# Adaptive-norm multi-head attention, then two windowed-attention and gated-MLP layers

A Trainium2 kernel in raw Bass, and a series of changes to it. Each change is traced through the code, then its result is given.

For each of two batch entries the kernel runs a 16-head attention block, taken two heads at a time, and then two layers of local attention over 16 windows of 128 tokens, each followed by a gated MLP. Every engine has its own instruction stream, and counting semaphores order them; `phase_end` adds a barrier between phases. In the attention phase `pe` passes values, row maxima, sums and output tiles to `dve` through a two-bank ring in `psum`, with `ring_full` counting items written and `ring_free` items released; the first head's maxima come from score tiles in all eight banks, under the same counts. In the local layers `pe` projects a window into banks 4 and 5, `act` squares it, `dve` and `pool` rotate and normalise it, and `pe` turns the result back into the same two banks. The stages for different windows overlap, and the waits inside a window are computed from a global window index.

## The inputs

The reference program's inputs, by name, type and shape:

~~~text
L0_attn_x: float32 [2, 2048, 256]
L0_attn_Wq: float32 [256, 1024]
L0_attn_bq: float32 [1024]
L0_attn_Wk: float32 [256, 1024]
L0_attn_bk: float32 [1024]
L0_attn_Wv: float32 [256, 1024]
L0_attn_bv: float32 [1024]
L0_attn_Wo: float32 [1024, 256]
L0_attn_bo: float32 [256]
L0_ffn_wqkv: float32 [2, 256, 1536]
L0_ffn_q_scale: float32 [2, 64]
L0_ffn_k_scale: float32 [2, 64]
L0_ffn_wo: float32 [2, 512, 256]
L0_ffn_ln_g: float32 [2, 256]
L0_ffn_ln_b: float32 [2, 256]
L0_ffn_w1: float32 [2, 256, 1364]
L0_ffn_b1: float32 [2, 1364]
L0_ffn_w2: float32 [2, 682, 256]
L0_ffn_b2: float32 [2, 256]
L0_c: float32 [2, 256]
L0_wmod: float32 [256, 1536]
~~~

## The kernel

This version passes the check below. Parts that the changes do not touch are left out, as marked.

~~~python
from contextlib import ExitStack
import numpy as np
import concourse.bass as bass
from concourse import mybir
F32 = mybir.dt.float32
F32R = mybir.dt.float32r
BF16 = mybir.dt.bfloat16
ALU = mybir.AluOpType
ACT = mybir.ActivationFunctionType
AX_X = mybir.AxisListType.X
P = 128
B, N, D = 2, 2048, 256
HALVES = D // P
T = 512
CHUNKS = N // T
EPS = 1e-5
HEADS, DH = 16, 64
PAIRS = HEADS // 2
KT = N // P
CP = CHUNKS // 2
STEPS = CP * KT
PRING = 4
SUM_DVE = (3, 7, 12)
SUM_POOL = tuple(k for k in range(KT) if k not in SUM_DVE)
JOIN = -1
POOL_SEQ = SUM_POOL[1:-1] + (JOIN,) + SUM_POOL[-1:]
POOL_OPS = len(POOL_SEQ)
DVE_OPS = len(SUM_DVE)
QK_ITEMS, V_ITEMS = CHUNKS, 4
V_TILES = KT // V_ITEMS
WO_ITEMS = CHUNKS * HALVES
RING_MAX = KT * CHUNKS
RING_PAIR = 2 * (RING_MAX + 1 + CP) + V_ITEMS + WO_ITEMS
RING_PRO = V_ITEMS + RING_MAX + 1
ATT_SCALE = 1.0 / np.sqrt(np.float32(DH))
LAYERS, LHEADS, WIN = 2, 8, 128
INNER = LHEADS * DH
LPAIRS = LHEADS // 2
WINDOWS = N // WIN
ITEMS = 2
IH = LHEADS // ITEMS
HID = int(D * 4 * 2 / 3)
HID_TILES = [(o, min(P, HID - o)) for o in range(0, HID, P)]
HT = len(HID_TILES)
HID_LAST = HID_TILES[-1][1]
HID_COLS = HID + HT * P
QK_SCALE = 8.0
MASKED = -1.0e30
# ... lines 49 to 71 left out
def adaln_block(nc, x, Wq, bq, Wk, bk, Wv, bv, Wo, bo, wqkv, q_scale, k_scale, wo, ln_g, ln_b, w1, b1, w2, b2,
            c_in, wmod, eye, rot, masks, out):
    ctx = ExitStack()
    with ctx, nc.allow_non_contiguous_dma(reason="small per-feature vectors, a feature a partition"):
        def sb(name, shape, dt=F32, at=ctx):
            return at.enter_context(nc.sbuf_tensor(name, shape, dt))
        def sem(name):
            return ctx.enter_context(nc.semaphore(name))
# ... lines 80 to 168 left out
        psum = ctx.enter_context(nc.psum_tensor("psum", [P, 8, T], F32))
        QK_B, V_B, OL_B, NORM_AT = 4, 6, 7, 3
        S_BANK, O_BANK, M_BANK = 0, 4, 6
# ... lines 172 to 204 left out
        GROUPS = STEPS // 2
        SUM0_GROUP = (KT + 5) // 2
        def max_places(outs):
            weight = [4] * (GROUPS - 1) + [0]
            weight[0] = 0
            weight[SUM0_GROUP + 1:SUM0_GROUP + 3] = [0, 2]
            for g in outs:
                weight[g] = 3
            return [-(-RING_MAX * sum(weight[:g + 1]) // sum(weight)) for g in range(GROUPS)]
# ... lines 214 to 243 left out
        IN_RING = ("max", "turn", "sum", "out", "proj_v")
# ... lines 245 to 254 left out
        FIRST, MIDDLE, LAST = 0, 1, 2
        PLAN = [pair_plan(True, False), pair_plan(False, False), pair_plan(False, True)]
        VALUES_READ = RING_PRO - WO_ITEMS - 1
        def place(which, hh, kind):
            return [r for k, _, r in PLAN[which][hh] if k == kind][-1]
        def head_index(b, hp, hh):
            return b * HEADS + hp * 2 + hh
        def ring_base(b, hp):
            return b * (RING_PAIR * PAIRS) + hp * RING_PAIR
        OFF_S, OFF_POOL, OFF_DVE, OFF_RING = STEPS, CP * POOL_OPS, CP * DVE_OPS, RING_PAIR
        def pool_used(kt):
            return 1 if kt == SUM_POOL[0] else POOL_SEQ.index(kt) + 1
        def phase_end(eng, b, phase):
            eng.drain().then_inc(bar, 1)
            eng.wait_ge(bar, b * (5 * PH) + 5 * (phase + 1))
            eng.sem_inc(bar_left, 1)
        LW_L = 16 * 10
        LW_B = LW_L * (1 + LAYERS)
        LN_B = CHUNKS * (2 + LAYERS)
        def ln_mean(pe, n, src):
            pe.wait_ge(ln_c, n + 1)
            for h in range(HALVES):
                mm = pe.matmul(psum[:, 0, :], ones_ln[:], src(h), start=(h == 0), stop=(h == HALVES - 1))
            mm.then_inc(ln_mu, 1)
        def ln_variance(pe, n, par):
            pe.wait_ge(ln_sq, n + 1)
            pe.wait_ge(ln_sd, n + 1)
            for h in range(HALVES):
                mm = pe.matmul(psum[:, 1, :], ones_ln[:], lns[par][:, h, :], start=(h == 0), stop=(h == HALVES - 1))
            mm.then_inc(ln_var, 1)
        def ln_square(act, n, par):
            act.wait_ge(ln_c, n + 2)
            act.wait_ge(ln_var, n + 1)
            act.activation(lns[par][:], lnc[par][:], ACT.Square).then_inc(ln_sq, 1)
        def ln_deviation(act, n, par):
            act.wait_ge(ln_var, n + 3)
            act.wait_ge(ln_done, n + 1)
            act.activation(lnr[par][:], psum[:, 1, :], ACT.Sqrt, bias=epst[:, 0:1]).then_inc(ln_sd, 1)
        def ln_centre(dve, n, par, src):
            dve.wait_ge(ln_mu, n + 1)
            dve.wait_ge(ln_done, n + 1)
            for h in range(HALVES):
                op = dve.tensor_tensor(lnc[par][:, h, :], src(h), psum[:, 0, :], ALU.subtract)
            op.then_inc(ln_c, 1)
        def ln_inverse(dve, n, par):
            dve.wait_ge(ln_sd, n + 2)
            dve.wait_ge(ln_sq, n + 1)
            dve.reciprocal(lnr[par][:], lnr[par][:]).then_inc(ln_r, 1)
        def ln_gain(dve, n, par, gain):
            dve.wait_ge(ln_r, n * 3 + 1)
            for h in range(HALVES):
                dve.scalar_tensor_tensor(lnc[par][:, h, :], lnc[par][:, h, :], gain(h), lnr[par][:],
                                         ALU.mult, ALU.mult).then_inc(ln_r, 1)
            dve.wait_ge(ln_r, n * 3 + 3)
        def ln_scale(dve, n, par, dst, gain, shift):
            ln_inverse(dve, n, par)
            ln_gain(dve, n, par, gain)
            for h in range(HALVES):
                op = dve.tensor_scalar(dst(h), lnc[par][:, h, :], shift(h), None, ALU.add)
            op.then_inc(ln_done, 1)
        def xt(c):
            return lambda h: xT[:, h, c * T:(c + 1) * T]
        def ln_pe(pe, n0):
            ln_mean(pe, n0, xt(0))
            for c in range(CHUNKS):
                if c + 1 < CHUNKS:
                    ln_mean(pe, n0 + c + 1, xt(c + 1))
                ln_variance(pe, n0 + c, c % 2)
        def ln_act(act, n0):
            ln_square(act, n0, 0)
            for c in range(CHUNKS):
                if c + 1 < CHUNKS:
                    ln_square(act, n0 + c + 1, (c + 1) % 2)
                ln_deviation(act, n0 + c, c % 2)
        def ln_dve(dve, n0, dst, gain, shift):
            ln_centre(dve, n0, 0, xt(0))
            for c in range(CHUNKS):
                if c + 1 < CHUNKS:
                    ln_centre(dve, n0 + c + 1, (c + 1) % 2, xt(c + 1))
                ln_scale(dve, n0 + c, c % 2, dst(c), gain, shift)
        def layer_index(b, l):
            return b * LAYERS + l
        def columns(t0, size, shifted=0):
            start = t0 + (1 - shifted)
            return slice(start, start + size) if isinstance(start, int) else bass.ds(start, size)
        def windows(eng, prologue, body):
            prologue()
            for par in range(2):
                body(0, par, par == 1, True, True)
            with eng.Fori(1, WINDOWS // 2 - 1) as i:
                for par in range(2):
                    body(i, par, True, True, True)
            for par in range(2):
                body(WINDOWS // 2 - 1, par, True, par == 0, False)
        def mlp(eng, prologue, chunk):
            prologue()
            with eng.Fori(0, CHUNKS // 2 - 1) as i:
                for par in range(2):
                    chunk(i, par, True)
            for par in range(2):
                chunk(CHUNKS // 2 - 1, par, par == 0)
        @block.sync
        def _(sp):
            for dst, src in ((identf[:], eye), (bo_t[:], bo.rearrange("(m p) -> p m", p=P)),
                             (bv_t[:], bv.rearrange("(m p) -> p m", p=P)),
                             (csil[:, 0, :], c_in[:, 0:P].rearrange("b p -> p b")),
                             (csil[:, 1, :], c_in[:, P:D].rearrange("b p -> p b")),
                             (wmod_sb, wmod.rearrange("(h p) n -> p h n", p=P)),
                             ):
                sp.dma_start(dst, src).then_inc(ld, 16)
            sp.dma_start(prob[0][:].rearrange("p (m n) -> p m n", n=D), Wo[0:4 * P, :].rearrange("(m p) n -> p m n", p=P)).then_inc(ld, 16)
            sp.dma_start(prob[1][:].rearrange("p (m n) -> p m n", n=D), Wo[4 * P:8 * P, :].rearrange("(m p) n -> p m n", p=P)).then_inc(ld, 16)
            sp.sem_inc(mrow, 16)
            with sp.Fori(0, B) as b:
                for t in range(KT):
                    if t >= 4:
                        sp.wait_ge(tp_full, b * KT + (t - 4) + 1)
                    sp.dma_start(tok[t % 4][:], x[bass.ds(b, 1), t * P:(t + 1) * P, :].rearrange("o p d -> (o p) d")).then_inc(x_in[t % 4], 16)
                phase_end(sp, b, PH_LOAD)
                phase_end(sp, b, PH_LN1)
                def load_head(hexpr, s):
                    cols = slice(hexpr * DH, hexpr * DH + DH) if isinstance(hexpr, int) else bass.ds(hexpr * DH, DH)
                    for w, lo in ((Wq, 0), (Wk, DH)):
                        sp.dma_start(wqk_h[s][:, :, lo:lo + DH], w[:, cols].rearrange("(h p) n -> p h n", p=P)).then_inc(w_in[s], 16)
                    sp.dma_start(bqk_h[s][0:DH, :], bq[cols].rearrange("(p o) -> p o", o=1)).then_inc(w_in[s], 16)
                    sp.dma_start(bqk_h[s][DH:P, :], bk[cols].rearrange("(p o) -> p o", o=1)).then_inc(w_in[s], 16)
                def load_wo(hp):
                    sp.dma_start(wo_p[:], Wo[bass.ds(hp * P, P), :]).then_inc(wo_in, 16)
                def load_wv(hp):
                    cols = slice(hp * P, hp * P + P) if isinstance(hp, int) else bass.ds(hp * P, P)
                    sp.dma_start(wv_p[:], Wv[:, cols].rearrange("(h p) n -> p h n", p=P)).then_inc(wv_in, 16)
                def store_max(b, hp, at, s):
                    sp.wait_ge(ring_free, OFF_RING + 2 + ring_base(b, hp) + at + 1)
                    sp.dma_start(qlm[s][DH:DH + 1, :].bitcast(F32).rearrange("o (t p) -> o t p", p=P),
                                 nmx[:].bitcast(F32)).then_inc(mrow, 16)
                def free_head(b, hp, hh):
                    sp.wait_ge(pj_dup, head_index(b, hp, hh) * QK_ITEMS + QK_ITEMS)
                    sp.wait_ge(pj_dve, head_index(b, hp, hh) * QK_ITEMS + QK_ITEMS)
                def pair(b, hp, which):
                    if which != LAST:
                        sp.wait_ge(ring_full, OFF_RING + ring_base(b, hp) + VALUES_READ)
                        load_wv(hp + 1)
                        for hh in range(2):
                            free_head(b, hp, hh)
                            load_head(hp * 2 + 2 + hh, hh)
                    if which != FIRST:
                        sp.wait_ge(ring_full, OFF_RING + ring_base(b, hp) + place(which, 0, "out") + 1)
                    load_wo(hp)
                    store_max(b, hp, place(which, 0, "turn"), 1)
# ... lines 404 to 417 left out
                def load_attention(l):
                    at_l = slice(l, l + 1) if isinstance(l, int) else bass.ds(l, 1)
                    sp.dma_start(rot_l[:], rot.rearrange("(w p) t d -> p w t d", p=P)).then_inc(lw_in, 16)
                    for h in range(HALVES):
                        sp.dma_start(wqkv_l[:, h, :], wqkv[at_l, h * P:(h + 1) * P, :].rearrange("o p n -> (o p) n")).then_inc(lw_in, 16)
                    sp.dma_start(wo_l[:], wo[at_l].rearrange("o (k p) n -> p (o k) n", p=P)).then_inc(lw_in, 16)
                    for j, v in ((0, q_scale), (2, k_scale)):
                        row = v[at_l, :]
                        sp.dma_start(scales[:, j, :], row.broadcast_to([P, DH])).then_inc(lw_in, 16)
                        for o in range(2):
                            sp.dma_start(scales[:, j + 1, o * 32:(o + 1) * 32], row[:, (1 - o) * 32:(2 - o) * 32].broadcast_to([P, 32])).then_inc(lw_in, 16)
                def load_mlp(l):
                    at_l = bass.ds(l, 1)
# ... lines 431 to 435 left out
                    for dst, src in ((vec_g, ln_g), (vec_b, ln_b), (vec_b2, b2)):
                        sp.dma_start(dst[:], src[at_l, :].rearrange("o (h p) -> p (o h)", p=P)).then_inc(l1_in, 16)
                    for j in range(2):
                        sp.dma_start(vec_b1[:, j, 0:HT - 1], b1[at_l, j * HID:j * HID + full].rearrange("o (k p) -> p (o k)", p=P)).then_inc(l1_in, 16)
# ... lines 440 to 455 left out
        def _(pool):
# ... lines 457 to 464 left out
            with pool.Fori(0, B) as b:
                phase_end(pool, b, PH_LOAD)
                phase_end(pool, b, PH_LN1)
                def head_sums(G):
                    for cp in range(CP):
                        for i, kt in enumerate(POOL_SEQ):
                            n = G * (CP * POOL_OPS) + OFF_POOL + cp * POOL_OPS + i
                            pool.wait_ge(pool_sum, n)
                            if kt == JOIN:
                                pool.wait_ge(dve_sum, G * (CP * DVE_OPS) + OFF_DVE + (cp + 1) * DVE_OPS)
                                pool.tensor_tensor(acc_p[cp][:], acc_p[cp][:], acc_d[cp][:], ALU.add).then_inc(pool_sum, 1)
                                continue
                            pool.wait_ge(exp_done, G * STEPS + cp * KT + kt + 1)
                            first = acc_p[cp] if i else prob[SUM_POOL[0] % PRING]
                            pool.tensor_tensor(acc_p[cp][:], first[:], prob[kt % PRING][:], ALU.add).then_inc(pool_sum, 1)
                with pool.Fori(0, PAIRS) as hp:
                    for hh in range(2):
                        head_sums(head_index(b, hp, hh))
                phase_end(pool, b, PH_ATT)
                phase_end(pool, b, PH_LN2)
                with pool.Fori(0, LAYERS) as l:
                    n0 = layer_index(b, l) * WINDOWS
                    def inverse_norm(n):
                        pool.wait_ge(ss_done, n * 2 + 2)
                        pool.tensor_tensor(rnorm[:], ssc[:], minus_half[:, 0:1].broadcast_to([P, 2 * LHEADS]), ALU.pow).then_inc(rn_done, 1)
                    def rotate_add(n):
                        pool.wait_ge(ru_done, n * 2 + 1)
                        pool.tensor_tensor(qk_u[:], qk_u[:], qk_w[:], ALU.add).then_inc(ru_done, 1)
                    def scale_probs(n, it):
                        pool.wait_ge(lrcp_done, n * ITEMS + it + 1)
                        hs = slice(it * IH, (it + 1) * IH)
                        pool.tensor_tensor(lp[:, hs, :], lp[:, hs, :], lrcp[:, hs].unsqueeze(2).broadcast_to([P, IH, 2 * WIN]), ALU.mult).then_inc(lp_done, 1)
                    def pool_prologue():
                        inverse_norm(n0)
                        rotate_add(n0)
                        inverse_norm(n0 + 1)
                        rotate_add(n0 + 1)
                    def pool_window(i, par, before, next1, next2):
                        n = n0 + i * 2 + par
                        scale_probs(n, 0)
                        scale_probs(n, 1)
                        if next2:
                            inverse_norm(n + 2)
                            rotate_add(n + 2)
                    windows(pool, pool_prologue, pool_window)
                    pool.wait_ge(w_hi, layer_index(b, l) * 2 + 1)
                    pool.tensor_tensor(w1_low[:, :, 0:2 * HID], w1_l[:, :, 0:2 * HID], w1_h[:, :, 0:2 * HID], ALU.subtract).then_inc(w_lo, 1)
                    pool.wait_ge(w_hi, layer_index(b, l) * 2 + 2)
                    pool.tensor_tensor(w2_low[:, 0:HT - 1, :], w2_l[:, 0:HT - 1, :], w2_h[:, 0:HT - 1, :], ALU.subtract).then_inc(w_lo, 1)
                    pool.wait_ge(w_lo, layer_index(b, l) * 3 + 2)
                    pool.tensor_tensor(w2_low[0:HID_LAST, HT - 1, :], w2_l[0:HID_LAST, HT - 1, :], w2_h[0:HID_LAST, HT - 1, :], ALU.subtract).then_inc(w_lo, 1)
                    phase_end(pool, b, PH_L0 + l * 2)
                    def gated_low(k, t, size):
                        pool.wait_ge(ug_hi, k + 1)
                        pool.wait_ge(ug_lo, k + 2)
                        pool.tensor_tensor(ug_l[t % 3][0:size, :], uf[t % 2][0:size, :], ug_h[t % 3][0:size, :], ALU.subtract).then_inc(ug_lo, 1)
# ... lines 521 to 526 left out
        def _(act):
# ... lines 528 to 531 left out
            with act.Fori(0, B) as b:
# ... lines 533 to 539 left out
                def project(G, s):
                    for i in range(QK_ITEMS):
                        cols = slice(i * T, (i + 1) * T)
                        ps = psum[:, S_BANK + i % 4, :]
                        act.wait_ge(pj_full, G * QK_ITEMS + i + 1)
                        act.activation(qhh[s][0:DH, cols], ps[0:DH], ACT.Identity, bias=bqk_h[s][0:DH, 0:1])
                        act.activation(klh[s][DH:P, cols], ps[DH:P], ACT.Identity, bias=bqk_h[s][DH:P, 0:1]).then_inc(pj_hi, 1)
                        act.wait_ge(pj_hi, G * QK_ITEMS + i + 1)
                        act.activation(qhh[s][DH:P, cols], qhh[s][0:DH, cols], ACT.Copy).then_inc(pj_dup, 1)
                def exps(G):
                    for t in range(STEPS):
# ... lines 551 to 571 left out
                with act.Fori(0, LAYERS) as l:
                    n0 = layer_index(b, l) * WINDOWS
                    def square(n):
                        act.wait_ge(qk_full, n + 1)
                        act.activation(qk_sq[:], psum[:, QK_B:QK_B + 2, :].rearrange("p a n -> p (a n)"), ACT.Square).then_inc(sq_done, 1)
                    def read_turned(n, par):
                        act.wait_ge(qkT_full, n + 1)
                        qT = psum[:, QK_B, :].rearrange("p (m n) -> p m n", n=WIN)
                        act.activation(q_even[0:DH], qT[0:DH], ACT.Copy)
                        act.activation(q_odd[DH:P], qT[DH:P], ACT.Copy)
                        act.activation(k_l[:, :, par, :], psum[:, QK_B + 1, :].rearrange("p (m n) -> p m n", n=WIN), ACT.Copy).then_inc(qkT_read, 1)
                    def read_values(n, par):
                        act.wait_ge(vl_full, n + 1)
                        act.activation(v_l[par][:], psum[:, V_B, :], ACT.Copy).then_inc(vl_read, 1)
# ... lines 586 to 592 left out
                    def read_probs(n, it):
                        act.wait_ge(lpT_full, n * ITEMS + it + 1)
                        act.activation(lpT[:, it * IH:(it + 1) * IH].rearrange("p h s n -> p (h s n)"),
                                       psum[:, 2 * it:2 * it + 2, :].rearrange("p a n -> p (a n)"), ACT.Copy).then_inc(lpT_read, 1)
# ... lines 597 to 603 left out
                    def act_prologue():
                        square(n0)
                        read_values(n0, 0)
                        read_turned(n0, 0)
                        square(n0 + 1)
# ... lines 609 to 627 left out
                    def act_norm(c, par):
                        ln_square(act, q0 + c, par)
                        ln_deviation(act, q0 + c, par)
# ... lines 631 to 647 left out
        def _(dve):
# ... lines 649 to 666 left out
            with dve.Fori(0, B) as b:
# ... lines 668 to 679 left out
                def proj_qk(G, s, i):
                    cols = slice(i * T, (i + 1) * T)
                    ps = psum[:, S_BANK + i % 4, :]
                    dve.wait_ge(pj_hi, G * QK_ITEMS + i + 1)
                    dve.tensor_copy(kh1[s][0:DH, cols], klh[s][DH:P, cols])
                    dve.scalar_tensor_tensor(qlm[s][0:DH, cols], ps[0:DH], bqk_h[s][0:DH, 0:1], qhh[s][0:DH, cols], ALU.add, ALU.subtract)
                    dve.scalar_tensor_tensor(klh[s][0:DH, cols], ps[DH:P], bqk_h[s][DH:P, 0:1], klh[s][DH:P, cols], ALU.add, ALU.subtract).then_inc(pj_dve, 1)
                def ring_wait(rb, i):
                    dve.wait_ge(ring_full, OFF_RING + rb + i + 1)
                    return psum[:, M_BANK + i % 2, :]
                def proj_v(rb, r, i):
                    ps = ring_wait(rb, r)
                    dve.tensor_copy(vv[:, i * V_TILES:(i + 1) * V_TILES, :], ps.rearrange("p (t d) -> p t d", d=P)).then_inc(ring_free, 1)
                def max_tile(rb, i, j):
                    ps = ring_wait(rb, i)
                    dve.tensor_reduce(mx4[:, j // CHUNKS, j % CHUNKS:j % CHUNKS + 1], ps, AX_X, ALU.max).then_inc(ring_free, 1)
                def max_all(rb, r):
                    dve.wait_ge(ring_free, OFF_RING + 2 + rb + r)
                    dve.tensor_reduce(mx1[:], mx4[:], AX_X, ALU.max).then_inc(mx_red, 1)
                def max_neg(G, rb, r):
                    ps = ring_wait(rb, r)
                    dve.wait_ge(mrow, G * 16 + 16)
                    dve.tensor_scalar(nmx[:], ps[0:KT, 0:P], -1.0, None, ALU.mult).then_inc(ring_free, 1)
                def add_sum(G, cp, j):
                    kt = SUM_DVE[j]
                    dve.wait_ge(exp_done, G * STEPS + cp * KT + kt + 1)
                    if j:
                        dve.wait_ge(dve_sum, G * (CP * DVE_OPS) + OFF_DVE + cp * DVE_OPS + j)
                        dve.tensor_tensor(acc_d[cp][:], acc_d[cp][:], prob[kt % PRING][:], ALU.add).then_inc(dve_sum, 1)
                    else:
                        dve.tensor_copy(acc_d[cp][:], prob[kt % PRING][:]).then_inc(dve_sum, 1)
                def normalise(G, rb, i, hh, cp):
                    ps = ring_wait(rb, i)
                    dve.reciprocal(rcp[:], ps).then_inc(ring_free, 1)
                    dve.wait_ge(ring_free, OFF_RING + 2 + rb + i + 1)
                    dve.wait_ge(pv_done, G * STEPS + OFF_S + (cp + 1) * KT)
                    for j in range(2):
# ... lines 717 to 720 left out
                def out_tile(rb, i, j):
                    ps = ring_wait(rb, i)
                    c, m = divmod(j, HALVES)
                    xs = xT[:, m, c * T:(c + 1) * T]
                    dve.scalar_tensor_tensor(xs, ps, modb[:, 4 + m:5 + m], xs, ALU.mult, ALU.add).then_inc(ring_free, 1)
                def head(b, hp, hh, plan):
                    G, rb, s = head_index(b, hp, hh), ring_base(b, hp), hh
# ... lines 728 to 740 left out
                        elif kind == "proj_qk":
                            proj_qk(G + 2, s, j)
                        elif kind == "proj_v":
                            proj_v(rb, r, j)
                        elif kind == "out":
                            out_tile(rb, r, j)
                for i in range(QK_ITEMS):
                    proj_qk(head_index(b, 0, 0), 0, i)
                for i in range(V_ITEMS):
                    proj_v(ring_base(b, 0), i, i)
                for i in range(QK_ITEMS):
                    proj_qk(head_index(b, 0, 1), 1, i)
                for qt in range(KT):
                    dve.wait_ge(ring_full, OFF_RING + ring_base(b, 0) + V_ITEMS + (qt + 1) * CHUNKS)
                    dve.tensor_reduce(mx4[:, qt, :], psum[:, 4 * (qt % 2):4 * (qt % 2) + 4, :], AX_X, ALU.max).then_inc(ring_free, CHUNKS)
                max_all(ring_base(b, 0), RING_PRO - 1)
                max_neg(head_index(b, 0, 0), ring_base(b, 0), RING_PRO - 1)
                for hh in range(2):
                    head(b, 0, hh, PLAN[FIRST][hh])
                with dve.Fori(1, PAIRS - 1) as hp:
                    for hh in range(2):
                        head(b, hp, hh, PLAN[MIDDLE][hh])
                for hh in range(2):
                    head(b, PAIRS - 1, hh, PLAN[LAST][hh])
                phase_end(dve, b, PH_ATT)
                ln_dve(dve, b * LN_B + CHUNKS, lambda c: lambda h: xf[:, h, columns(c * T, T)],
                       lambda h: modb[:, 8 + h:9 + h], lambda h: modb[:, 6 + h:7 + h])
# ... lines 768 to 770 left out
                for z in (xf[:, :, 0:1], x1[:, :, 0:1], q_even[DH:P], q_odd[0:DH],
                          w1_h[:, :, 2 * HID:].bitcast(F32), w1_low[:, :, 2 * HID:].bitcast(F32)):
                    dve.memset(z, 0.0)
                dve.tensor_copy(identb[:], identf[:]).then_inc(msk_ok, 1)
                phase_end(dve, b, PH_LN2)
                with dve.Fori(0, LAYERS) as l:
                    n0 = layer_index(b, l) * WINDOWS
                    def window_input(n, w, par):
                        for h in range(HALVES):
                            op = dve.tensor_scalar(hc[par][:, h, :], xf[:, h, columns(w * WIN, WIN, shifted=h)], 1.0, None, ALU.mult)
                        op.then_inc(hc_ok, 1)
                    def rotate_start(n, w):
                        dve.wait_ge(sq_done, n + 1)
                        dve.tensor_reduce(ssq[:], qk_sq[:].rearrange("p (h d) -> p h d", d=DH), AX_X, ALU.add).then_inc(ss_done, 1)
                        dve.wait_ge(ss_done, n * 2 + 1)
                        dve.tensor_scalar(ssc[:], ssq[:], 1e-24, None, ALU.max).then_inc(ss_done, 1)
                        at = bass.ds(w, 1) if not isinstance(w, int) else slice(w, w + 1)
                        qk = psum[:, QK_B:QK_B + 2, :].rearrange("p a (h d) -> p a h d", d=DH)
                        u = qk_u[:].rearrange("p (a h d) -> p a h d", a=2, d=DH)
                        v = qk_w[:].rearrange("p (a h d) -> p a h d", a=2, d=DH)
                        tab = rot_l[:, at].rearrange("p o (a t) d -> p (o a) t d", a=2)
                        for a in range(2):
                            dve.tensor_tensor(u[:, a], qk[:, a], tab[:, a, 0:1, :].broadcast_to([P, LHEADS, DH]), ALU.mult)
                            for o in range(2):
                                dst, src = slice(o * 32, (o + 1) * 32), slice((1 - o) * 32, (2 - o) * 32)
                                op = dve.tensor_tensor(v[:, a, :, dst], qk[:, a, :, src],
                                                       tab[:, a, 1:2, dst].broadcast_to([P, LHEADS, 32]), ALU.mult)
                        op.then_inc(ru_done, 1)
                    def rotate_norm(n):
                        dve.wait_ge(ru_done, n * 2 + 2)
                        dve.wait_ge(rn_done, n + 1)
                        dve.tensor_tensor(qk_w[:].rearrange("p (h d) -> p h d", d=DH), qk_u[:].rearrange("p (h d) -> p h d", d=DH),
                                          rnorm[:].unsqueeze(2).broadcast_to([P, 2 * LHEADS, DH]), ALU.mult).then_inc(rot_done, 1)
                    def item_max(n, it):
                        hs = slice(it * IH, (it + 1) * IH)
                        dve.wait_ge(ls_full, n * ITEMS + it + 1)
                        dve.tensor_reduce(lmax[:, hs], psum[:, 2 * it:2 * it + 2, :].rearrange("p a (h k) -> p (a h) k", k=2 * WIN), AX_X, ALU.max).then_inc(lmx_done, 1)
                        dve.wait_ge(lmx_done, n * ITEMS + it + 1)
                        dve.tensor_scalar(lneg[:, hs], lmax[:, hs], -QK_SCALE, None, ALU.mult).then_inc(lneg_done, 1)
                    def item_rcp(n, it):
                        hs = slice(it * IH, (it + 1) * IH)
                        dve.wait_ge(lexp_done, n * ITEMS + it + 1)
                        dve.reciprocal(lrcp[:, hs], lsum[:, hs]).then_inc(lrcp_done, 1)
                    def dve_prologue():
                        window_input(n0, 0, 0)
                        window_input(n0 + 1, 1, 1)
                        dve.memset(k_l[:, :, 1, :], 0.0)
                        dve.memset(v_l[1][:], 0.0).then_inc(zp_ok, 1)
                        dve.wait_ge(lw_in, b * LW_B + (l + 1) * LW_L)
                        dve.tensor_tensor(rot_l[:].rearrange("p w t d -> p w (t d)"), rot_l[:].rearrange("p w t d -> p w (t d)"),
                                          scales[:].rearrange("p t d -> p (t d)").unsqueeze(1).broadcast_to([P, WINDOWS, 4 * DH]), ALU.mult).then_inc(rot_ok, 1)
                        dve.wait_ge(rot_ok, layer_index(b, l) + 1)
                        rotate_start(n0, 0)
                        rotate_norm(n0)
                        rotate_start(n0 + 1, 1)
                    def residual(n, w):
                        dve.wait_ge(lo_full, n + 1)
                        cols = columns(w * WIN, WIN)
                        dve.tensor_tensor(x1[:, :, cols], xf[:, :, cols], psum[:, OL_B, 0:HALVES * WIN].rearrange("p (h n) -> p h n", n=WIN), ALU.add).then_inc(lo_read, 1)
                    def dve_window(i, par, before, next1, next2):
                        w = i * 2 + par
                        n = n0 + w
                        item_max(n, 0)
                        item_max(n, 1)
                        item_rcp(n, 0)
                        if next1:
                            rotate_norm(n + 1)
                        if before:
                            residual(n - 1, w - 1)
                        item_rcp(n, 1)
                        if next2:
                            dve.wait_ge(vl_full, n + 1)
                            window_input(n + 2, w + 2, par)
                            rotate_start(n + 2, w + 2)
                        if not next1:
                            residual(n, w)
                    windows(dve, dve_prologue, dve_window)
                    phase_end(dve, b, PH_L0 + l * 2)
                    m0, q0 = layer_index(b, l) * CHUNKS, b * LN_B + 2 * CHUNKS + l * CHUNKS
                    dve.wait_ge(l1_in, (layer_index(b, l) + 1) * (16 * 11))
                    def gain(h):
                        return vec_g[:, h:h + 1]
                    def shift(h):
                        return vec_b[:, h:h + 1]
                    def shifted_src(c):
                        return lambda h: x1[:, h, columns(c * T, T, shifted=h)]
# ... lines 857 to 864 left out
                    def dve_mlp_prologue():
                        ln_centre(dve, q0, 0, shifted_src(0))
                        ln_inverse(dve, q0, 0)
                        ln_gain(dve, q0, 0, gain)
                        split_norm(m0, q0, 0)
                    def dve_chunk(i, par, has_next):
                        c = i * 2 + par
                        m = m0 + c
                        for t, (o, size) in enumerate(HID_TILES):
# ... lines 874 to 878 left out
                            dve.scalar_tensor_tensor(uf[t % 2][0:size, :], psum[0:size, 2 + t % 2, :], vec_b1[0:size, 0, t:t + 1], gl[t % 2][0:size, :],
                                                     ALU.add, ALU.mult).then_inc(ug_done, 1)
                            if has_next and t == NORM_AT:
                                ln_inverse(dve, q0 + c + 1, 1 - par)
# ... lines 883 to 901 left out
        def _(pe):
# ... lines 903 to 913 left out
            pe.wait_ge(cst, 2)
            pe.wait_ge(su_d, 8)
            pe.sem_inc(ring_full, OFF_RING)
            pe.sem_inc(pv_done, OFF_S)
            pe.sem_inc(ln_var, 2)
            pe.sem_inc(down_done, 3)
            with pe.Fori(0, B) as b:
# ... lines 921 to 930 left out
                def ring_slot(rb, r):
                    pe.wait_ge(ring_free, OFF_RING + rb + r + 1)
                    return psum[:, M_BANK + r % 2, :]
                def proj_qk(G, s, i, use):
                    if i == 0:
                        pe.wait_ge(w_in[s], 64 * use)
                    for h in range(HALVES):
                        mm = pe.matmul(psum[:, S_BANK + i, :], wqk_h[s][:, h, :], hT[:, h, i * T:(i + 1) * T],
                                       start=(h == 0), stop=(h == HALVES - 1))
                    mm.then_inc(pj_full, 1)
                def proj_v(rb, r, i, use):
                    ps = ring_slot(rb, r)
                    if i == 0:
                        pe.wait_ge(wv_in, 16 * use)
                    for t in range(V_TILES):
                        tt = i * V_TILES + t
                        for h in range(HALVES):
                            mm = pe.matmul(ps[:, t * P:(t + 1) * P], hT[:, h, tt * P:(tt + 1) * P], wv_p[:, h, :],
                                           start=(h == 0), stop=(h == HALVES - 1))
                    mm.then_inc(ring_full, 1)
                def max_tile(rb, r, s, j):
                    qt, c = divmod(j, CHUNKS)
                    ps = ring_slot(rb, r)
                    pe.matmul(ps, qhh[s][0:DH, qt * P:(qt + 1) * P], kh1[s][0:DH, c * T:(c + 1) * T],
                              start=True, stop=True).then_inc(ring_full, 1)
                def turn(G, rb, r):
                    ps = ring_slot(rb, r)
                    pe.wait_ge(mx_red, G + 1)
                    pe.transpose(ps[0:KT, 0:P], mx1[:], identf[:]).then_inc(ring_full, 1)
                def projected(G, items):
                    pe.wait_ge(pj_dup, G * QK_ITEMS + items)
                    pe.wait_ge(pj_dve, G * QK_ITEMS + items)
                def scores(G, s, t):
                    cp, kt = divmod(t, KT)
# ... lines 965 to 973 left out
                def values(G, rb, s, t):
                    cp, kt = divmod(t, KT)
                    if s == 0 and t == 0:
                        pe.wait_ge(ring_free, OFF_RING + 2 + rb + VALUES_READ)
                    pe.wait_ge(exp_done, G * STEPS + t + 1)
                    if kt == 0:
# ... lines 980 to 984 left out
                def sums(G, rb, r, cp):
                    ps = ring_slot(rb, r)
                    pe.wait_ge(pool_sum, G * (CP * POOL_OPS) + OFF_POOL + (cp + 1) * POOL_OPS)
                    for j in range(2):
                        mm = pe.matmul(ps[j * DH:(j + 1) * DH], ones[:], acc_p[cp][:, j * T:(j + 1) * T], start=True, stop=True)
                    mm.then_inc(ring_full, 1)
                def out_tile(G, rb, r, j, use):
                    c, m = divmod(j, HALVES)
                    ps = ring_slot(rb, r)
                    if j == 0:
                        pe.wait_ge(wo_in, 16 * use)
                        pe.wait_ge(o_free, G * CP + CP + CP)
                    pe.matmul(ps, wo_p[:, m * P:(m + 1) * P], oT[:, c * T:(c + 1) * T], start=True, stop=True).then_inc(ring_full, 1)
                def head(b, hp, hh, which):
                    G, rb, s = head_index(b, hp, hh), ring_base(b, hp), hh
# ... lines 1000 to 1020 left out
                        elif kind == "out":
                            if tail:
                                out_tile(G, rb, r, j, b * PAIRS + hp + 1)
                            else:
                                out_tile(G - 1, rb, r, j, b * PAIRS + hp)
                for i in range(QK_ITEMS):
                    proj_qk(head_index(b, 0, 0), 0, i, b * PAIRS + 1)
                for i in range(V_ITEMS):
                    proj_v(ring_base(b, 0), i, i, b * PAIRS + 1)
                projected(head_index(b, 0, 0), QK_ITEMS)
                for i in range(QK_ITEMS):
                    proj_qk(head_index(b, 0, 1), 1, i, b * PAIRS + 1)
                projected(head_index(b, 0, 1), QK_ITEMS)
                for qt in range(KT):
                    pe.wait_ge(ring_free, OFF_RING + 2 + ring_base(b, 0) + V_ITEMS + max(qt - 1, 0) * CHUNKS)
                    for c in range(CHUNKS):
                        mm = pe.matmul(psum[:, 4 * (qt % 2) + c, :], qhh[0][0:DH, qt * P:(qt + 1) * P], kh1[0][0:DH, c * T:(c + 1) * T],
                                       start=True, stop=True)
                    mm.then_inc(ring_full, CHUNKS)
                turn(head_index(b, 0, 0), ring_base(b, 0), RING_PRO - 1)
                pe.sem_inc(bar_left, 1)
                for hh in range(2):
                    head(b, 0, hh, FIRST)
                with pe.Fori(1, PAIRS - 1) as hp:
                    for hh in range(2):
                        head(b, hp, hh, MIDDLE)
                for hh in range(2):
                    head(b, PAIRS - 1, hh, LAST)
                phase_end(pe, b, PH_ATT)
                ln_pe(pe, b * LN_B + CHUNKS)
                phase_end(pe, b, PH_LN2)
                with pe.Fori(0, LAYERS) as l:
# ... lines 1053 to 1055 left out
                    def project_qk(n, par):
                        pe.wait_ge(hc_ok, n + 1)
                        pe.wait_ge(qkT_read, n + 1)
                        for a in range(2):
                            for h in range(HALVES):
                                mm = pe.matmul(psum[:, QK_B + a, :], hc[par][:, h, :], wqkv_l[:, h, a * INNER:(a + 1) * INNER],
                                               start=(h == 0), stop=(h == HALVES - 1))
                        mm.then_inc(qk_full, 1)
                    def project_v(n, par):
                        pe.wait_ge(vl_read, n + 1)
                        for h in range(HALVES):
                            mm = pe.matmul(psum[:, V_B, :], hc[par][:, h, :], wqkv_l[:, h, 2 * INNER:3 * INNER],
                                           start=(h == 0), stop=(h == HALVES - 1))
                        mm.then_inc(vl_full, 1)
                    def turn_qk(n):
                        pe.wait_ge(rot_done, n + 1)
                        for a in range(2):
                            for p in range(LPAIRS):
                                mm = pe.transpose(psum[:, QK_B + a, p * WIN:(p + 1) * WIN], qk_w[:, a * INNER + p * P:a * INNER + (p + 1) * P], identf[:])
                        mm.then_inc(qkT_full, 1)
# ... lines 1076 to 1118 left out
                    def pe_prologue():
                        project_qk(n0, 0)
                        project_v(n0, 0)
                        turn_qk(n0)
                        project_qk(n0 + 1, 1)
                        pe.wait_ge(zp_ok, layer_index(b, l) + 1)
# ... lines 1125 to 1145 left out
                    def shifted_src(c):
                        return lambda h: x1[:, h, columns(c * T, T, shifted=h)]
                    def pe_mlp_prologue():
                        ln_mean(pe, q0, shifted_src(0))
                        ln_variance(pe, q0, 0)
# ... lines 1151 to 1174 left out
                    def pe_mlp_prologue():
                        ln_mean(pe, q0, shifted_src(0))
                        ln_variance(pe, q0, 0)
                        pe.wait_ge(w_lo, (layer_index(b, l) + 1) * 3)
                        up(m0, q0, 0, 0)
# ... lines 1180 to 1204 left out
_INS = ["L0_attn_x", "L0_attn_Wq", "L0_attn_bq", "L0_attn_Wk", "L0_attn_bk", "L0_attn_Wv", "L0_attn_bv", "L0_attn_Wo",
        "L0_attn_bo", "L0_ffn_wqkv", "L0_ffn_q_scale", "L0_ffn_k_scale", "L0_ffn_wo", "L0_ffn_ln_g", "L0_ffn_ln_b",
        "L0_ffn_w1", "L0_ffn_b1", "L0_ffn_w2", "L0_ffn_b2", "L0_c", "L0_wmod"]
def kernel(**inputs):
# ... lines 1209 to 1213 left out
    args = [nc.dram_tensor(n, a.shape, mybir.dt.from_np(a.dtype), kind="ExternalInput").ap() for n, a in arrays.items()]
    out = nc.dram_tensor("out", (B, N, D), F32, kind="ExternalOutput").ap()
# ... lines 1216 to 1219 left out
~~~

## The check

Each version is built for the chip and then run in the instruction-level simulator with its race detector on. The run must end, and the outputs must be finite and agree with the reference within bounds. A version can fail by a data race (a PSUM bank conflict among them), a semaphore race, a deadlock, NaN or inf, wrong values, a read of memory that it has not written, or a refusal by the build. The simulator fills memory that was never written with NaN and refuses most reads of bytes that still belong to an earlier tile.

## Change 1, to the kernel above

~~~diff
--- before.py
+++ after.py
@@ -487,25 +487,19 @@
                     def inverse_norm(n):
                         pool.wait_ge(ss_done, n * 2 + 2)
                         pool.tensor_tensor(rnorm[:], ssc[:], minus_half[:, 0:1].broadcast_to([P, 2 * LHEADS]), ALU.pow).then_inc(rn_done, 1)
-                    def rotate_add(n):
-                        pool.wait_ge(ru_done, n * 2 + 1)
-                        pool.tensor_tensor(qk_u[:], qk_u[:], qk_w[:], ALU.add).then_inc(ru_done, 1)
                     def scale_probs(n, it):
                         pool.wait_ge(lrcp_done, n * ITEMS + it + 1)
                         hs = slice(it * IH, (it + 1) * IH)
                         pool.tensor_tensor(lp[:, hs, :], lp[:, hs, :], lrcp[:, hs].unsqueeze(2).broadcast_to([P, IH, 2 * WIN]), ALU.mult).then_inc(lp_done, 1)
                     def pool_prologue():
                         inverse_norm(n0)
-                        rotate_add(n0)
                         inverse_norm(n0 + 1)
-                        rotate_add(n0 + 1)
                     def pool_window(i, par, before, next1, next2):
                         n = n0 + i * 2 + par
                         scale_probs(n, 0)
                         scale_probs(n, 1)
                         if next2:
                             inverse_norm(n + 2)
-                            rotate_add(n + 2)
                     windows(pool, pool_prologue, pool_window)
                     pool.wait_ge(w_hi, layer_index(b, l) * 2 + 1)
                     pool.tensor_tensor(w1_low[:, :, 0:2 * HID], w1_l[:, :, 0:2 * HID], w1_h[:, :, 0:2 * HID], ALU.subtract).then_inc(w_lo, 1)
@@ -750,9 +744,8 @@
                     proj_v(ring_base(b, 0), i, i)
                 for i in range(QK_ITEMS):
                     proj_qk(head_index(b, 0, 1), 1, i)
-                for qt in range(KT):
-                    dve.wait_ge(ring_full, OFF_RING + ring_base(b, 0) + V_ITEMS + (qt + 1) * CHUNKS)
-                    dve.tensor_reduce(mx4[:, qt, :], psum[:, 4 * (qt % 2):4 * (qt % 2) + 4, :], AX_X, ALU.max).then_inc(ring_free, CHUNKS)
+                for j in range(RING_MAX):
+                    max_tile(ring_base(b, 0), V_ITEMS + j, j)
                 max_all(ring_base(b, 0), RING_PRO - 1)
                 max_neg(head_index(b, 0, 0), ring_base(b, 0), RING_PRO - 1)
                 for hh in range(2):
@@ -796,6 +789,9 @@
                                 op = dve.tensor_tensor(v[:, a, :, dst], qk[:, a, :, src],
                                                        tab[:, a, 1:2, dst].broadcast_to([P, LHEADS, 32]), ALU.mult)
                         op.then_inc(ru_done, 1)
+                    def rotate_add(n):
+                        dve.wait_ge(ru_done, n * 2 + 1)
+                        dve.tensor_tensor(qk_u[:], qk_u[:], qk_w[:], ALU.add).then_inc(ru_done, 1)
                     def rotate_norm(n):
                         dve.wait_ge(ru_done, n * 2 + 2)
                         dve.wait_ge(rn_done, n + 1)
@@ -821,6 +817,7 @@
                                           scales[:].rearrange("p t d -> p (t d)").unsqueeze(1).broadcast_to([P, WINDOWS, 4 * DH]), ALU.mult).then_inc(rot_ok, 1)
                         dve.wait_ge(rot_ok, layer_index(b, l) + 1)
                         rotate_start(n0, 0)
+                        rotate_add(n0)
                         rotate_norm(n0)
                         rotate_start(n0 + 1, 1)
                     def residual(n, w):
@@ -831,6 +828,8 @@
                         w = i * 2 + par
                         n = n0 + w
                         item_max(n, 0)
+                        if next1:
+                            rotate_add(n + 1)
                         item_max(n, 1)
                         item_rcp(n, 0)
                         if next1:
@@ -1030,13 +1029,8 @@
                 projected(head_index(b, 0, 0), QK_ITEMS)
                 for i in range(QK_ITEMS):
                     proj_qk(head_index(b, 0, 1), 1, i, b * PAIRS + 1)
-                projected(head_index(b, 0, 1), QK_ITEMS)
-                for qt in range(KT):
-                    pe.wait_ge(ring_free, OFF_RING + 2 + ring_base(b, 0) + V_ITEMS + max(qt - 1, 0) * CHUNKS)
-                    for c in range(CHUNKS):
-                        mm = pe.matmul(psum[:, 4 * (qt % 2) + c, :], qhh[0][0:DH, qt * P:(qt + 1) * P], kh1[0][0:DH, c * T:(c + 1) * T],
-                                       start=True, stop=True)
-                    mm.then_inc(ring_full, CHUNKS)
+                for j in range(RING_MAX):
+                    max_tile(ring_base(b, 0), V_ITEMS + j, 0, j)
                 turn(head_index(b, 0, 0), ring_base(b, 0), RING_PRO - 1)
                 pe.sem_inc(bar_left, 1)
                 for hh in range(2):
~~~

The change moves `rotate_add` from `pool` to `dve`, and makes the prologue's row maxima go through `max_tile` one ring slot at a time, without the second `projected` wait. Two things are to be checked: whether every read of the second head's projections in `psum` precedes the next writes to those banks, and whether `rotate_add(n + 1)` runs between that window's `rotate_start` and `rotate_norm`.

`proj_qk` on `pe` puts the second head in `psum[:, S_BANK + i, :]`, banks 0 to 3. `project` on `act` reads a bank before raising `pj_hi`, and `proj_qk` on `dve` waits for that `pj_hi` before its own reads. `max_tile` writes `psum[:, M_BANK + r % 2, :]`, bank 6 or 7, for all 64 items. `turn` then waits for `mx_red`, which `max_all` raises after 68 items are freed. `dve` runs in order, so its reads precede that increment. PE matmuls start and complete in program order (the Trainium skill, TensorE page), so the next writes to banks 0 to 3, after `turn`, follow every read. The second head's SBUF copies, which the removed wait also covered, are first read by `pe` in `head`, after `turn`; the same chain covers all of them but the last `pj_dup` copy, whose later wait is not printed.

`rotate_start(n + 2, w + 2)` closes window n. One window later `rotate_add` for it follows `item_max(n, 0)`, and `rotate_norm` follows `item_rcp(n, 0)`. The products and the add each raise `ru_done` once; the add waits for `n * 2 + 1` and the norm for `n * 2 + 2`. The prologue adds once and `next1` holds in 15 windows: 16 adds and 32 increments a layer, as the global index needs. `rotate_add` runs in its place every time.

Verdict: it passes the check.

Result: the version passed the check.

## Change 2, on top of change 1

~~~diff
--- before.py
+++ after.py
@@ -364,6 +364,7 @@
                 sp.dma_start(dst, src).then_inc(ld, 16)
             sp.dma_start(prob[0][:].rearrange("p (m n) -> p m n", n=D), Wo[0:4 * P, :].rearrange("(m p) n -> p m n", p=P)).then_inc(ld, 16)
             sp.dma_start(prob[1][:].rearrange("p (m n) -> p m n", n=D), Wo[4 * P:8 * P, :].rearrange("(m p) n -> p m n", p=P)).then_inc(ld, 16)
+            sp.wait_ge(su_d, 8)
             sp.sem_inc(mrow, 16)
             with sp.Fori(0, B) as b:
                 for t in range(KT):
@@ -1029,8 +1030,13 @@
                 projected(head_index(b, 0, 0), QK_ITEMS)
                 for i in range(QK_ITEMS):
                     proj_qk(head_index(b, 0, 1), 1, i, b * PAIRS + 1)
-                for j in range(RING_MAX):
-                    max_tile(ring_base(b, 0), V_ITEMS + j, 0, j)
+                projected(head_index(b, 0, 1), QK_ITEMS)
+                for qt in range(KT):
+                    pe.wait_ge(ring_free, OFF_RING + 2 + ring_base(b, 0) + V_ITEMS + max(qt - 1, 0) * CHUNKS)
+                    for c in range(CHUNKS):
+                        mm = pe.matmul(psum[:, 4 * (qt % 2) + c, :], qhh[0][0:DH, qt * P:(qt + 1) * P], kh1[0][0:DH, c * T:(c + 1) * T],
+                                       start=True, stop=True)
+                    mm.then_inc(ring_full, CHUNKS)
                 turn(head_index(b, 0, 0), ring_base(b, 0), RING_PRO - 1)
                 pe.sem_inc(bar_left, 1)
                 for hh in range(2):
~~~

The change makes `sp` wait on `su_d` before its first `mrow` increment, and has `pe` compute the prologue's scores four banks at a time again. Two things are to be checked: whether the bank that `dve`'s `max_tile` reads for each item is the one `pe` wrote it to, and whether `su_d` reaches 8 without anything `sp` does after its wait.

With `qt` = 0, `pe` writes `psum[:, 4 * (qt % 2) + c, :]`, banks 0 to 3, then raises `ring_full` by 4. That carries the count past what item 4, the first maximum, needs on `dve`. `ring_wait` returns `psum[:, M_BANK + i % 2, :]`, so `max_tile` reads bank 6 for item 4, whose scores are in bank 0.

For `qt` = 0 and 1 the term `max(qt - 1, 0) * CHUNKS` is 0, so both wait only for the four `proj_v` items to be freed. `pe` goes on to `qt` = 1 and banks 4 to 7. Its `c` = 2 matmul writes bank 6 while `dve` reads bank 6 for item 4, and no wait orders the two. The Trainium skill's PSUM page makes that a collision on the chip. The read also takes the wrong data, but that would show only in the compared outputs, after the race.

`sp.wait_ge(su_d, 8)` stands below all eight `ld` transfers, with `sem_inc(mrow, 16)` and the batch loop after it. The lines raising `su_d` are not printed; the bank mismatch decides without them.

Verdict: it fails with a data race.

Result: the version failed with a data race.

~~~text
PsumBankConflict: PSUM bank conflict (core 0): DVE READ(psum) and the earlier PE WRITE(psum) both use PSUM bank 6, partitions 0-31, and nothing orders them: the earlier instruction is PE instruction #143 and engine DVE is only synchronized with PE instructions through #140. Two engines may not access one 2048-byte PSUM bank within the same 32-partition quadrant at the same time, reads included and whether or not their bytes overlap (here partitions 0-127 on PE and 0-127 on DVE): the bank is one single-ported RAM per partition and the hardware does not arbitrate. On trn2 the NEFF runs to completion and NRT reports TRAINIUM_NC_ERROR_TYPE_PSUM_COLLISION (NRT_EXEC_COMPLETED_WITH_ERR, code 1004), a colliding read can return corrupted data and a colliding Activation or DVE write is mostly dropped; measured for every pairing of a PE write, an Activation read or write and a DVE read or write in one block, clean across quadrants and across banks. Order the two with a semaphore wait, or put them on different banks. (neuron-cc's scheduler fences such pairs, in a pass concourse does not run; Tile serializes the accesses to each PSUM bank.)
[cut]
~~~

## Change 3, to the kernel above

~~~diff
--- before.py
+++ after.py
@@ -487,25 +487,19 @@
                     def inverse_norm(n):
                         pool.wait_ge(ss_done, n * 2 + 2)
                         pool.tensor_tensor(rnorm[:], ssc[:], minus_half[:, 0:1].broadcast_to([P, 2 * LHEADS]), ALU.pow).then_inc(rn_done, 1)
-                    def rotate_add(n):
-                        pool.wait_ge(ru_done, n * 2 + 1)
-                        pool.tensor_tensor(qk_u[:], qk_u[:], qk_w[:], ALU.add).then_inc(ru_done, 1)
                     def scale_probs(n, it):
                         pool.wait_ge(lrcp_done, n * ITEMS + it + 1)
                         hs = slice(it * IH, (it + 1) * IH)
                         pool.tensor_tensor(lp[:, hs, :], lp[:, hs, :], lrcp[:, hs].unsqueeze(2).broadcast_to([P, IH, 2 * WIN]), ALU.mult).then_inc(lp_done, 1)
                     def pool_prologue():
                         inverse_norm(n0)
-                        rotate_add(n0)
                         inverse_norm(n0 + 1)
-                        rotate_add(n0 + 1)
                     def pool_window(i, par, before, next1, next2):
                         n = n0 + i * 2 + par
                         scale_probs(n, 0)
                         scale_probs(n, 1)
                         if next2:
                             inverse_norm(n + 2)
-                            rotate_add(n + 2)
                     windows(pool, pool_prologue, pool_window)
                     pool.wait_ge(w_hi, layer_index(b, l) * 2 + 1)
                     pool.tensor_tensor(w1_low[:, :, 0:2 * HID], w1_l[:, :, 0:2 * HID], w1_h[:, :, 0:2 * HID], ALU.subtract).then_inc(w_lo, 1)
@@ -784,18 +778,23 @@
                         dve.tensor_reduce(ssq[:], qk_sq[:].rearrange("p (h d) -> p h d", d=DH), AX_X, ALU.add).then_inc(ss_done, 1)
                         dve.wait_ge(ss_done, n * 2 + 1)
                         dve.tensor_scalar(ssc[:], ssq[:], 1e-24, None, ALU.max).then_inc(ss_done, 1)
+                        rotate_terms(n, w, 0)
+                    def rotate_terms(n, w, a):
                         at = bass.ds(w, 1) if not isinstance(w, int) else slice(w, w + 1)
-                        qk = psum[:, QK_B:QK_B + 2, :].rearrange("p a (h d) -> p a h d", d=DH)
-                        u = qk_u[:].rearrange("p (a h d) -> p a h d", a=2, d=DH)
-                        v = qk_w[:].rearrange("p (a h d) -> p a h d", a=2, d=DH)
-                        tab = rot_l[:, at].rearrange("p o (a t) d -> p (o a) t d", a=2)
-                        for a in range(2):
-                            dve.tensor_tensor(u[:, a], qk[:, a], tab[:, a, 0:1, :].broadcast_to([P, LHEADS, DH]), ALU.mult)
-                            for o in range(2):
-                                dst, src = slice(o * 32, (o + 1) * 32), slice((1 - o) * 32, (2 - o) * 32)
-                                op = dve.tensor_tensor(v[:, a, :, dst], qk[:, a, :, src],
-                                                       tab[:, a, 1:2, dst].broadcast_to([P, LHEADS, 32]), ALU.mult)
-                        op.then_inc(ru_done, 1)
+                        qk = psum[:, QK_B + a, :].rearrange("p (h d) -> p h d", d=DH)
+                        half = slice(a * INNER, (a + 1) * INNER)
+                        u = qk_u[:, half].rearrange("p (h d) -> p h d", d=DH)
+                        v = qk_w[:, half].rearrange("p (h d) -> p h d", d=DH)
+                        tab = rot_l[:, at, 2 * a:2 * a + 2].rearrange("p o t d -> p (o t) d")
+                        dve.tensor_tensor(u, qk, tab[:, 0:1, :].broadcast_to([P, LHEADS, DH]), ALU.mult)
+                        for o in range(2):
+                            dst, src = slice(o * 32, (o + 1) * 32), slice((1 - o) * 32, (2 - o) * 32)
+                            op = dve.tensor_tensor(v[:, :, dst], qk[:, :, src], tab[:, 1:2, dst].broadcast_to([P, LHEADS, 32]), ALU.mult)
+                        if a == 1:
+                            op.then_inc(ru_done, 1)
+                    def rotate_add(n):
+                        dve.wait_ge(ru_done, n * 2 + 1)
+                        dve.tensor_tensor(qk_u[:], qk_u[:], qk_w[:], ALU.add).then_inc(ru_done, 1)
                     def rotate_norm(n):
                         dve.wait_ge(ru_done, n * 2 + 2)
                         dve.wait_ge(rn_done, n + 1)
@@ -821,6 +820,8 @@
                                           scales[:].rearrange("p t d -> p (t d)").unsqueeze(1).broadcast_to([P, WINDOWS, 4 * DH]), ALU.mult).then_inc(rot_ok, 1)
                         dve.wait_ge(rot_ok, layer_index(b, l) + 1)
                         rotate_start(n0, 0)
+                        rotate_terms(n0, 0, 1)
+                        rotate_add(n0)
                         rotate_norm(n0)
                         rotate_start(n0 + 1, 1)
                     def residual(n, w):
@@ -831,9 +832,12 @@
                         w = i * 2 + par
                         n = n0 + w
                         item_max(n, 0)
+                        if next1:
+                            rotate_terms(n + 1, w + 1, 1)
                         item_max(n, 1)
                         item_rcp(n, 0)
                         if next1:
+                            rotate_add(n + 1)
                             rotate_norm(n + 1)
                         if before:
                             residual(n - 1, w - 1)
~~~

The change moves `rotate_add` to `dve` and splits the rotation products by half, the second half being computed by `rotate_terms` in the following window. Two things are to be checked: whether bank `QK_B + 1` of `psum` keeps a window's projection until `rotate_terms(n + 1, w + 1, 1)` has read it, and whether the single `ru_done` increment orders both halves before `rotate_add`.

`project_qk(n + 1)` fills banks 4 and 5. Two later steps write bank 5. `turn_qk(n + 1)` waits for `rot_done`, raised by `rotate_norm(n + 1)`. `project_qk(n + 2)` waits for `hc_ok`, raised by `window_input(n + 2, w + 2, par)`. In `dve_window` both raising calls stand after `rotate_terms(n + 1, w + 1, 1)`, on one in-order queue. The only other reader, `square(n + 1)`, finished before `rotate_start` passed `sq_done`. Bank 5 therefore keeps the projection until the second half is read, with no engine beside `dve` on it.

`rotate_terms` issues three products per half, and only the last one with `a == 1` raises `ru_done`. The first half stands earlier in the same in-order queue, with at least the second half's three products between it and `rotate_add`. `rotate_add` waits for `n * 2 + 1`, that last product; this is the semaphore the Trainium skill's VectorE page wants for a same-engine read after write. `rotate_norm` waits for `n * 2 + 2`. The second half and the add each run once in the prologue and in 15 windows: 16 times, 32 increments a layer, so every count is met and both halves precede the add.

Verdict: it passes the check.

Result: the version passed the check.
